# A change to a kernel

A Trainium2 kernel in raw Bass. Each change is traced through the code before it is run; then its result is given, and at the end why.

## The inputs

The reference program's inputs, by name, type and shape:

~~~text
L0_attn_x: float32 [4, 512, 128]
L0_attn_norm_w: float32 [2, 128]
L0_attn_in_proj_w: float32 [2, 512, 128]
L0_attn_conv_w: float32 [2, 256, 4]
L0_attn_conv_b: float32 [2, 256]
L0_attn_x_proj_w: float32 [2, 40, 256]
L0_attn_dt_w: float32 [2, 256, 8]
L0_attn_dt_b: float32 [2, 256]
L0_attn_A_log: float32 [2, 256, 16]
L0_attn_Dp: float32 [2, 256]
L0_attn_out_w: float32 [2, 128, 256]
L0_ffn_Wr: float32 [128, 8]
L0_ffn_br: float32 [8]
L0_ffn_W1: float32 [8, 128, 512]
L0_ffn_b1: float32 [8, 512]
L0_ffn_W2: float32 [8, 512, 128]
L0_ffn_b2: float32 [8, 128]
~~~

## The kernel

This version passes the check below. Parts that the changes do not touch are left out, as marked.

~~~python
from contextlib import ExitStack
import concourse.bass as bass
import numpy as np
from concourse import mybir
F32 = mybir.dt.float32
F32R = mybir.dt.float32r
ALU = mybir.AluOpType
ACT = mybir.ActivationFunctionType
AX = mybir.AxisListType
TABLES = "natural_log_exp_and_others"
D = 128
NB = 4
L = 512
E = 8
# ... lines 15 to 17 left out
TT = L // 128
EI = 256
ET = EI // 128
NS = 16
R = 8
KC = 4
NL = 2
CH = 64
NC = L // CH
UN = NC * ET
CW = NS * CH
# ... lines 29 to 33 left out
XW = 32 + 2 * NS
PACK_IN = [("in_w", 2 * EI), ("xp", ET * XW), ("conv_w", ET * KC), ("conv_b", ET), ("dt_b", ET),
           ("a_log", ET * NS), ("norm_w", 1), ("dt_w", EI)]
PACK_OUT = [("out_w", ET * D), ("dp", ET)]
# ... lines 38 to 45 left out
class Ffn:
# ... lines 47 to 49 left out
    def build(self):
# ... lines 51 to 57 left out
        with ExitStack() as ctx:
            def sb(name, shape, dtype=F32):
                return ctx.enter_context(nc.sbuf_tensor(f"{name}_{tag}", shape, dtype))
            def sem(name):
                return ctx.enter_context(nc.semaphore(f"{name}_{tag}"))
            ps = ctx.enter_context(nc.psum_tensor(f"ps_{tag}", [128, 8, 512], F32))
# ... lines 64 to 68 left out
            w = [sb("w1", [D, S1, 128]), sb("w2", [128, S1, D])]
# ... lines 70 to 72 left out
            b2 = sb("b2", [D, E])
            wr = sb("wr", [D, E])
# ... lines 75 to 78 left out
            xn = sb("xn", [D, NB, L])
            xh = sb("xn_high", [D, NB, L], F32R)
            xl = sb("xn_low", [D, NB, L], F32R)
            hf = sb("hidden", [128, RING, L])
            hh = sb("hidden_high", [128, RING, L], F32R)
            hl = sb("hidden_low", [128, RING, L], F32R)
            yb = sb("yb", [D, 2 * E, L])
            prod = sb("prod", [D, 2, L])
            acc = sb("acc", [D, L])
# ... lines 88 to 99 left out
            gh = sb("gates_high", [E, L], F32R)
            gl = sb("gates_low", [E, L], F32R)
# ... lines 102 to 156 left out
            with nc.Block() as block:
# ... lines 158 to 175 left out
                def _(pe):
# ... lines 177 to 187 left out
                    for t in range(G):
                        mm = pe.matmul(ps_logit[:, t * E:(t + 1) * E], xn[:, t // TT, (t % TT) * 128:(t % TT + 1) * 128], wr[:, :],
                                       start=True, stop=True)
                    mm.then_inc(s_log, 1)
# ... lines 192 to 211 left out
                    def gate_transposes(c):
                        pe.wait_ge(s_gtok, c + 1)
                        pe.sem_inc(s_passed, 1)
                        for t in range(TT):
                            mm = pe.transpose(ps_gT[:, t * 128:(t + 1) * 128], g_tok[:, t, :], ident[:, :])
                        mm.then_inc(s_gt, 1)
# ... lines 218 to 431 left out
class Mamba:
    def __init__(self, nc, x, ones, ident, dram):
        self.nc, self.x, self.ones, self.ident, self.dram = nc, x, ones, ident, dram
    def build(self):
        nc, x, dram, ones, ident = self.nc, self.x, self.dram, self.ones, self.ident
        PAIRS = NL * NB
        with ExitStack() as ctx:
            def sb(name, shape):
                return ctx.enter_context(nc.sbuf_tensor(name, shape, F32))
            def sem(name):
                return ctx.enter_context(nc.semaphore(name))
            ps = ctx.enter_context(nc.psum_tensor("ps_m", [128, 8, 512], F32))
            ps_v = [ps[:, 2 * et:2 * et + 2, :].rearrange("p b (n t) -> p (b n) t", t=CH) for et in range(ET)]
            ps_v_half = [[ps[:, 2 * et + b, :] for b in range(2)] for et in range(ET)]
            ps_uT = ps[0:CH, 4, 0:EI]
            ps_carry = ps[0:NS, 4, EI:2 * EI]
            bank_a, bank_b, bank_c = ps[:, 5, :], ps[:, 6, :], ps[:, 7, :]
            bank_of = (bank_b, bank_c)
            a = sb("a", [D, NB, L])
# ... lines 451 to 454 left out
            decay = sb("decay", [128, 2, ET, HC, NS, CH])
            decay0 = sb("decay0", [128, 2, ET, HC, NS])
            cb = sb("cb", [128, NC, NS, CH])
            g = [sb(f"g{p}", [CH + NS, NS, CH]) for p in range(2)]
            su = [sb(f"su{p}", [CH + NS, EI]) for p in range(2)]
            h = [sb(f"h{k}", [128, NS, CH]) for k in range(4)]
            hc = [sb(f"hc{k}", [128, NS, CH]) for k in range(4)]
            carry_in = sb("carry_in", [128, 2, NS])
            sq = sb("sq_m", [D, L])
            rs = sb("rs_m", [D, L])
            xr = sb("xr", [D, L])
            cv = [sb(f"cv{et}", [128, KC - 1 + L]) for et in range(ET)]
            conv = [sq, rs]
            sig = [sb(f"sig{et}", [128, L]) for et in range(ET)]
            xb = [sb(f"xb{p}", [128, ET, L]) for p in range(2)]
            sz = [sb(f"sz{p}", [128, ET, L]) for p in range(2)]
            u = [sb(f"u{p}", [128, ET, L]) for p in range(2)]
            bt = [sb(f"bt{p}", [CH, NC, NS]) for p in range(2)]
            dtc = sb("dtc", [CH + NS, L])
            dtr, csb, zeros = dtc[0:R, :], dtc[32:32 + NS, :], dtc[CH:CH + NS, 0:EI]
            mag, ex, lg = sq, rs, xr
            delta = sb("delta", [128, ET, L])
            aexp = sb("aexp", [128, ET * NS])
            aneg = [sb(f"aneg{p}", [128, ET * NS]) for p in range(2)]
            y = u
            ln_x, ln_sq, ln_rs = (lambda c, t=t: t[c // ET][:, c % ET, :] for t in (u, sz, xb))
            s_c = sem("m_constants_loaded")
            s_init = sem("m_fills_done")
            s_eps = sem("m_eps_filled")
            s_wi = sem("m_in_weights_loaded")
            s_wo = [sem(f"m_out_weights{p}_loaded") for p in range(2)]
            s_mean = sem("m_mean_ready")
            s_lnx = sem("m_centred_ready")
            s_lnsq = sem("m_ln_squares_ready")
            s_lnvar = sem("m_ln_variance_ready")
            s_lnlog = sem("m_ln_log_ready")
            s_lnrs = sem("m_ln_rstd_ready")
            s_a = sem("m_layernorm_ready")
            s_sq = sem("m_squares_ready")
            s_ms = sem("m_mean_square_ready")
            s_log = sem("m_log_ready")
            s_rs = sem("m_rstd_ready")
            s_xr = sem("m_normed_ready")
            s_xi = sem("m_inner_product_ready")
            s_cv = sem("m_inner_copied")
            s_z = sem("m_gate_product_ready")
            s_zc = sem("m_gate_copied")
            s_zs = sem("m_gate_sigmoid_step")
            s_zsig = sem("m_gate_sigmoid_ready")
            s_sz = sem("m_gate_silu_ready")
            s_tap0 = sem("m_conv_first_tap")
            s_cd = sem("m_conv_step")
# ... lines 507 to 513 stand in the diff
            s_ex = sem("m_dt_exp_ready")
            s_sp = sem("m_dt_log_and_relu_ready")
            s_sd = sem("m_softplus_step")
            s_delta = sem("m_delta_ready")
            s_u = sem("m_u_ready")
            s_al = sem("m_a_exp_ready")
            s_an = sem("m_a_ready")
            s_da = sem("m_decay_ready")
            s_d0 = sem("m_decay0_ready")
            s_d0c = sem("m_decay0_copied")
            s_cs_st = sem("m_c_stored")
            s_cb = [sem(f"m_c{c}_spread") for c in range(NC)]
            s_g = sem("m_kernel_ready")
            s_uT = sem("m_uT_ready")
            s_ca = sem("m_carry_product_ready")
            s_su = sem("m_scan_inputs_ready")
            s_v = sem("m_v_ready")
            s_ci = sem("m_carry_in_ready")
            s_cad = sem("m_carry_added")
            s_scan = sem("m_scan_done")
            s_hc = sem("m_hc_ready")
            s_y = sem("m_y_reduced")
            s_yd = sem("m_y_skip_added")
            s_yg = sem("m_y_gated")
            s_op = sem("m_out_product_ready")
            s_res = sem("m_residual_added")
            s_end = sem("m_x_updated")
            s_passed = {name: sem(f"m_wait_passed_{name}") for name in ("pe", "pool", "sp", "dve")}
            def wi(name, k=0, n=1, rows=128):
                at = COL_IN[name] + k
                return w_in[0:rows, at:at + n]
            def wo(p, name, k=0, n=1):
                at = COL_OUT[name] + k
                return w_out[p][:, at:at + n]
            def is0(i):
                return isinstance(i, int) and i == 0
            def pairs(eng, prologue, slot, epilogue):
                def body(i, p, prev, more):
                    for c in range(NC):
                        for et in range(ET):
                            slot(i, p, c, et, prev, more)
                prologue()
                body(0, 0, False, True)
                with eng.Fori(0, PAIRS // 2 - 1) as j:
                    body(j * 2 + 1, 1, True, True)
                    body(j * 2 + 2, 0, True, True)
                body(PAIRS - 1, 1, True, False)
                epilogue()
            with nc.Block() as block:
                @block.sync
                def _(sp):
                    sp.dma_start(kern[:, :], dram["kern"]).then_inc(s_c, 16)
                    for p in range(2):
                        sp.dma_start(g[p][CH:CH + NS, :, :], dram["carry_kern"]).then_inc(s_c, 16)
# ... lines 568 to 582 left out
                    def store_c(i):
                        sp.wait_ge(s_xpc, i * 3 + 2)
                        sp.sem_inc(s_passed["sp"], 1)
                        if not is0(i):
                            for k in range(NC):
                                sp.wait_ge(s_cb[k], i * 16)
                        sp.dma_start(dram["c_scratch"].rearrange("c n t -> n c t"),
                                     csb.rearrange("n (c t) -> n c t", t=CH)).then_inc(s_cs_st, 16)
                        sp.wait_ge(s_cs_st, i * 16 + 16)
                        sp.sem_inc(s_passed["sp"], 1)
                    def spread_c(i, k):
                        if not is0(i):
                            sp.wait_ge(s_hc, (i - 1) * UN + ET * (k + 1))
                        sp.dma_start(cb[:, k, :, :], dram["c_scratch"][k:k + 1, :, :].broadcast_to([128, NS, CH]))\
                          .then_inc(s_cb[k], 16)
                    def prologue():
                        load_in(0)
                        load_out(0, 0)
                        store_c(0)
                        load_in(1)
                        for k in range(NC):
                            spread_c(0, k)
                    def slot(i, p, c, et, prev, more):
                        if more and c == NC - 1 and et == 1:
                            load_out(i + 1, 1 - p)
                            store_c(i + 1)
                            for k in range(NC - 2):
                                spread_c(i + 1, k)
                            load_in(i + 2)
                            for k in range(NC - 2, NC):
                                spread_c(i + 1, k)
                    pairs(sp, prologue, slot, lambda: None)
                @block.tensor
                def _(pe):
# ... lines 617 to 647 stand in the diff
                        if c == 0:
                            pe.wait_ge(s_u, i * ET + ET)
                        pe.sem_inc(s_passed["pe"], 1)
# ... lines 651 to 661 stand in the diff
                        for c in range(NB):
                            pe.wait_ge(s_lnsq, c + 1)
# ... lines 664 to 674 stand in the diff
                    def slot(i, p, c, et, prev, more):
                        k, n = c * ET + et, i + 1
                        q = i * NC + c
                        if et == 0:
                            pe.wait_ge(s_su, q + 1)
                            pe.wait_ge(s_g, q + 1)
                            if c < NC - 1:
                                transposes(i, p, c + 1)
                                pe.matmul(ps_carry, g[c % 2][:, :, CH - 1], su[c % 2][:, :], start=True, stop=True).then_inc(s_ca, 1)
                            elif more:
                                transposes(n, 1 - p, 0)
                        if not (is0(i) and c == 0):
                            pe.wait_ge(s_scan, (q - 1) * ET + et + 1)
                        for b in range(2):
# ... lines 689 to 712 stand in the diff
                        if not is0(i):
                            act.wait_ge(s_delta, i * ET)
                        if not (isinstance(i, int) and i < NB):
                            act.wait_ge(s_res, i - NB + 1 if isinstance(i, int) else i - 2)
                        act.activation(sq[:, :].unsqueeze(1), a[:, bass.ds(i & (NB - 1), 1), :], ACT.Square).then_inc(s_sq, 1)
                    def rstd(i):
                        act.wait_ge(s_ms, i + 1)
# ... lines 720 to 729 stand in the diff
                            act.wait_ge(s_xb, i * ET)
                        act.activation(conv[et][:, :], cv[et][:, 0:L], ACT.Identity, scale=wi("conv_w", et * KC), bias=wi("conv_b", et))\
                           .then_inc(s_tap0, 1)
                    def a_exp(i):
                        act.wait_ge(s_wi, i * 16 + 16)
                        act.activation(aexp[:, :], wi("a_log", 0, ET * NS), ACT.Exp).then_inc(s_al, 1)
                    def sigmoid(dst, src, step, count):
                        act.activation(dst, src, ACT.Exp, scale=-1.0).then_inc(step, 1)
                        act.wait_ge(step, count + 1)
                        act.activation(dst, dst, ACT.Ln, bias=1.0).then_inc(step, 1)
                        act.wait_ge(step, count + 2)
                        return act.activation(dst, dst, ACT.Exp, scale=-1.0)
# ... lines 742 to 764 stand in the diff
                        act.wait_ge(s_dtp, i * ET + et + 1)
                        if et:
                            act.wait_ge(s_delta, i * ET + et)
                        act.activation(mag[:, :], bank_of[et], ACT.Abs, bias=wi("dt_b", et)).then_inc(s_mag, 1)
                        act.wait_ge(s_mag, i * ET + et + 1)
                        act.activation(ex[:, :], mag[:, :], ACT.Exp, scale=-1.0).then_inc(s_ex, 1)
                        act.wait_ge(s_ex, i * ET + et + 1)
                        act.activation(lg[:, :], ex[:, :], ACT.Ln, bias=1.0).then_inc(s_sp, 1)
                        if et == 0 and not is0(i):
                            act.wait_ge(s_da, i * 2 * ET * NS)
                            act.wait_ge(s_u, i * ET)
                        act.activation(delta[:, et, :], bank_of[et], ACT.Relu, bias=wi("dt_b", et)).then_inc(s_sp, 1)
                    def decays(i, p, half, first, last):
                        for m in range(first, last):
                            et, n = m // NS, m % NS
                            act.activation(decay[:, half, et, :, n, :],
                                           delta[:, et, half * L // 2:(half + 1) * L // 2].rearrange("p (c t) -> p c t", t=CH),
                                           ACT.Exp, scale=aneg[p][:, m:m + 1]).then_inc(s_da, 1)
                    def scan_inputs(i, p, c):
                        act.wait_ge(s_uT, i * NC + c + 1)
                        if c:
                            act.wait_ge(s_ca, i * (NC - 1) + c)
                        if not (is0(i) and c < 2):
                            act.wait_ge(s_v, (i * NC + c - 1) * ET)
                        act.activation(su[c % 2][0:CH, :], ps_uT, ACT.Copy)
                        carried = zeros if c == 0 else ps_carry
                        act.activation(su[c % 2][CH:CH + NS, :], carried, ACT.Copy).then_inc(s_su, 1)
                    def prologue():
                        act.preload_act_table_set(TABLES)
                        act.wait_ge(s_init, 3)
                        act.wait_ge(s_eps, 1)
                        def ln_squares(c):
                            act.wait_ge(s_lnx, c + 1)
                            act.activation(ln_sq(c), ln_x(c), ACT.Square).then_inc(s_lnsq, 1)
                        def ln_rstd(first, last):
                            for c in range(first, last):
                                act.wait_ge(s_lnvar, c + 1)
                                act.activation(ln_rs(c), ps[:, c, :], ACT.Ln, bias=eps[:, 0:1]).then_inc(s_lnlog, 1)
                            for c in range(first, last):
                                act.wait_ge(s_lnlog, c + 1)
                                act.activation(ln_rs(c), ln_rs(c), ACT.Exp, scale=-0.5).then_inc(s_lnrs, 1)
                        ln_squares(0)
                        ln_rstd(0, 1)
                        act.wait_ge(s_a, 1)
                        squares(0)
# ... lines 810 to 822 stand in the diff
                        copy_b(0, 0)
                        for et in range(ET):
                            softplus(0, et)
                        scan_inputs(0, 0, 0)
                        act.wait_ge(s_delta, ET)
                        act.wait_ge(s_an, 1)
                        decays(0, 0, 0, 0, ET * NS)
                        squares(1)
                        rstd(1)
                    second = [8, 5, 8, 3, 3, 5]
                    first = {11: 8, 12: 8, 13: 8, 14: 8}
                    def slot(i, p, c, et, prev, more):
                        k, n = c * ET + et, i + 1
                        if et == 0:
                            if c < NC - 1:
# ... lines 838 to 862 stand in the diff
                            decays(i, p, 1, sum(second[:k]), sum(second[:k + 1]))
                        if more and k in first:
                            if k == 11:
                                act.wait_ge(s_an, n + 1)
                                act.wait_ge(s_scan, i * UN + UN // 2)
                            done = sum(v for s, v in first.items() if s < k)
                            act.wait_ge(s_delta, n * ET + 1 + done // NS)
                            decays(n, 1 - p, 0, done, done + first[k])
                        if more and k == 12:
                            squares(n + 1)
                        if more and k == 14:
                            rstd(n + 1)
                    pairs(act, prologue, slot, lambda: None)
                @block.gpsimd
                def _(pool):
                    def kernel_of(i, p, c):
                        if c == 0:
                            pool.wait_ge(s_xpc, i * 3 + 3)
                        if not (is0(i) and c < 2):
                            pool.wait_ge(s_v, (i * NC + c - 1) * ET)
                        if c > 1:
                            pool.wait_ge(s_ca, i * (NC - 1) + c - 1)
                        elif c == 0 and not is0(i):
                            pool.wait_ge(s_ca, i * (NC - 1))
                        pool.tensor_tensor(g[c % 2][0:CH, :, :], kern[:, :].unsqueeze(1).broadcast_to([CH, NS, CH]),
                                           bt[p][:, c, :].unsqueeze(2).broadcast_to([CH, NS, CH]), ALU.mult).then_inc(s_g, 1)
                    def first_decays(i, half):
                        pool.wait_ge(s_da, (i * 2 + half + 1) * ET * NS)
                        pool.sem_inc(s_passed["pool"], 1)
                        d0 = decay[:, half, :, :, :, 0].rearrange("p e c n -> p (e c n)")
                        pool.tensor_copy(decay0[:, half, :, :, :].rearrange("p e c n -> p (e c n)"), d0).then_inc(s_d0c, 1)
                        pool.wait_ge(s_d0c, i * 2 + half + 1)
                        pool.sem_inc(s_passed["pool"], 1)
                        pool.memset(d0, 0.0).then_inc(s_d0, 1)
# ... lines 897 to 903 left out
                    def prologue():
                        pool.memset(zeros, 0.0).then_inc(s_init, 1)
                        pool.wait_ge(s_init, 1)
                        for et in range(ET):
                            pool.memset(cv[et][:, 0:KC - 1], 0.0).then_inc(s_init, 1)
# ... lines 909 to 912 left out
                    def slot(i, p, c, et, prev, more):
                        if et == 1:
                            if c < NC - 2:
                                kernel_of(i, p, c + 2)
                            elif more:
# ... lines 918 to 921 left out
                        if et == 0 and c == NC - 1 and more:
                            first_decays(i + 1, 0)
                    pairs(pool, prologue, slot, lambda: None)
                @block.vector
                def _(dve):
                    def normed(i):
                        dve.wait_ge(s_rs, i + 1)
                        dve.wait_ge(s_wi, i * 16 + 16)
                        dve.scalar_tensor_tensor(xr[:, :].unsqueeze(1), a[:, bass.ds(i & (NB - 1), 1), :], wi("norm_w"),
                                                 rs[:, :].unsqueeze(1), ALU.mult, ALU.mult).then_inc(s_xr, 1)
                    def convolution(i, et):
                        def tap(k):
                            def op():
                                if k == 1:
                                    dve.wait_ge(s_tap0, i * ET + et + 1)
                                else:
                                    dve.wait_ge(s_cd, (i * ET + et) * (KC - 1) + k - 1)
                                dve.scalar_tensor_tensor(conv[et][:, :], cv[et][:, k:k + L], wi("conv_w", et * KC + k), conv[et][:, :],
                                                         ALU.mult, ALU.add).then_inc(s_cd, 1)
                            return op
                        return [tap(k) for k in range(1, KC)]
                    def inner_silu(i, p, et):
                        dve.wait_ge(s_cs, i * ET + et + 1)
                        dve.tensor_tensor(xb[p][:, et, :], conv[et][:, :], sig[et][:, :], ALU.mult).then_inc(s_xb, 1)
                    def gate_silu(i, p, et):
                        dve.wait_ge(s_zsig, i * ET + et + 1)
                        dve.tensor_tensor(sz[p][:, et, :], sz[p][:, et, :], sig[et][:, :], ALU.mult).then_inc(s_sz, 1)
                    def negative_a(i, p):
                        dve.wait_ge(s_al, i + 1)
                        if not (isinstance(i, int) and i < 2):
                            dve.wait_ge(s_da, (i - 1) * 2 * ET * NS)
                        dve.tensor_scalar(aneg[p][:, :], aexp[:, :], -1.0, None, ALU.mult).then_inc(s_an, 1)
                    def softplus(i, p, et):
# ... lines 955 to 962 left out
                        def power2():
                            dve.wait_ge(s_sd, n + 2)
                            dve.tensor_tensor(mag[:, :], mag[:, :], ex[:, :], ALU.mult).then_inc(s_sd, 1)
                        def power1():
                            dve.wait_ge(s_sd, n + 3)
                            dve.scalar_tensor_tensor(mag[:, :], mag[:, :], -0.5, ex[:, :], ALU.add, ALU.mult).then_inc(s_sd, 1)
                        def power0():
                            dve.wait_ge(s_sd, n + 4)
                            dve.scalar_tensor_tensor(mag[:, :], mag[:, :], 1.0, ex[:, :], ALU.add, ALU.mult).then_inc(s_sd, 1)
                        def choose():
                            dve.wait_ge(s_sd, n + 5)
                            dve.wait_ge(s_sp, (i * ET + et) * 2 + 1)
                            dve.sem_inc(s_passed["dve"], 1)
                            dve.copy_predicated(lg[:, :], sig[et][:, :].bitcast(mybir.dt.uint32), mag[:, :]).then_inc(s_sd, 1)
                        def add_relu():
                            dve.wait_ge(s_sd, n + 6)
                            dve.wait_ge(s_sp, (i * ET + et) * 2 + 2)
                            dve.tensor_tensor(delta[:, et, :], delta[:, et, :], lg[:, :], ALU.add).then_inc(s_delta, 1)
                        def times_x():
                            dve.wait_ge(s_delta, i * ET + et + 1)
                            dve.tensor_tensor(u[p][:, et, :], delta[:, et, :], xb[p][:, et, :], ALU.mult).then_inc(s_u, 1)
                        return [small, power3, power2, power1, power0, choose, add_relu, times_x]
                    def reduce_states(i, p, k):
                        c, et = k // ET, k % ET
                        dve.wait_ge(s_hc, (i * NC + c) * ET + et + 1)
                        dve.tensor_reduce(y[p][:, et, c * CH:(c + 1) * CH], hc[(c % 2) * ET + et][:, :, :].rearrange("p n t -> p t n"),
                                          AX.X, ALU.add).then_inc(s_y, 1)
                    def gated_output(i, p):
                        for et in range(ET):
                            dve.wait_ge(s_y, (i * NC + NC - 1) * ET + et + 1)
                            dve.wait_ge(s_wo[p], (i // 2) * 16 + 16 if isinstance(i, int) else (i >> 1) * 16 + 16)
                            dve.scalar_tensor_tensor(xb[p][:, et, :], xb[p][:, et, :], wo(p, "dp", et), y[p][:, et, :], ALU.mult, ALU.add)\
                               .then_inc(s_yd, 1)
                        for et in range(ET):
# ... lines 997 to 1003 stand in the diff
                    CONV_SLOTS = (2, 3)
                    PLUS_SLOTS = (9, 10, 11, 12)
                    def prologue():
                        dve.memset(eps[:, :], EPS).then_inc(s_eps, 1)
                        for c in range(NB):
                            dve.wait_ge(s_mean, c + 1)
                            dve.tensor_tensor(ln_x(c), x[:, c, :], ps[:, c, :], ALU.subtract).then_inc(s_lnx, 1)
                        def normalise(c):
                            dve.wait_ge(s_lnx, c + 1)
                            dve.wait_ge(s_lnrs, c + 1)
                            dve.tensor_tensor(a[:, c, :], ln_x(c), ln_rs(c), ALU.mult).then_inc(s_a, 1)
                        normalise(0)
                        dve.wait_ge(s_a, 1)
                        normed(0)
                        for c in range(1, NB):
                            normalise(c)
                        for et in range(ET):
                            for op in convolution(0, et):
                                op()
                        negative_a(0, 0)
                        for et in range(ET):
                            inner_silu(0, 0, et)
                        for et in range(ET):
                            for op in softplus(0, 0, et):
                                op()
                        normed(1)
                    def slot(i, p, c, et, prev, more):
                        k, n = c * ET + et, i + 1
                        un = i * UN + k
                        half, ch = c // HC, c % HC
                        carries = i * (UN - ET) + k - ET
                        between = []
                        if more and k in CONV_SLOTS:
                            between = convolution(n, CONV_SLOTS.index(k))
                        if more and k in PLUS_SLOTS:
                            between = softplus(n, 1 - p, PLUS_SLOTS.index(k) // 2)
                            between = between[:4] if PLUS_SLOTS.index(k) % 2 == 0 else between[4:]
                        def step_between():
                            if between:
                                between.pop(0)()
                        if c:
                            dve.wait_ge(s_ci, carries + 1)
                            dve.wait_ge(s_v, un + 1)
                            dve.tensor_tensor(ps_v[et][:, :, 0], ps_v[et][:, :, 0], carry_in[:, et, :], ALU.add).then_inc(s_cad, 1)
                        step_between()
                        if ET <= k + 1 < UN:
                            c2, e2 = (k + 1) // ET, (k + 1) % ET
                            if k + 1 == UN // 2:
                                dve.wait_ge(s_d0, i * 2 + 2)
                            dve.wait_ge(s_scan, un)
                            dve.tensor_tensor(carry_in[:, e2, :], decay0[:, c2 // HC, e2, c2 % HC, :], h[(k - 1) % 4][:, :, CH - 1], ALU.mult)\
                               .then_inc(s_ci, 1)
                        step_between()
                        if k >= BEHIND:
                            reduce_states(i, p, k - BEHIND)
                        elif prev:
                            reduce_states(i - 1, 1 - p, UN + k - BEHIND)
                        if c:
                            dve.wait_ge(s_cad, carries + 1)
                        step_between()
                        if k % (UN // 2) == 0:
                            dve.wait_ge(s_d0, i * 2 + half + 1)
                        dve.wait_ge(s_v, un + 1)
                        if not (is0(i) and c < 2):
                            dve.wait_ge(s_hc, un - 3)
                        dve.tensor_tensor_scan(h[k % 4][:, :, :].rearrange("p n t -> p (n t)"),
                                               decay[:, half, et, ch, :, :].rearrange("p n t -> p (n t)"),
                                               ps_v[et].rearrange("p n t -> p (n t)"), 0.0, ALU.mult, ALU.add).then_inc(s_scan, 1)
                        while between:
# ... lines 1073 to 1079 stand in the diff
                        if more and k == 6:
                            negative_a(n, 1 - p)
                        if k in (8, 9):
                            gate_silu(i, p, k - 8)
                        if more and k == 15:
                            if not (isinstance(i, int) and i == PAIRS - 2):
                                normed(n + 1)
                    def epilogue():
                        for k in range(UN - BEHIND, UN):
                            reduce_states(PAIRS - 1, 1, k)
                        gated_output(PAIRS - 1, 1)
                        residual(PAIRS - 1)
                        dve.wait_ge(s_res, PAIRS)
                        dve.tensor_tensor(x[:, :, :], x[:, :, :], a[:, :, :], ALU.add).then_inc(s_end, 1)
                        dve.wait_ge(s_end, 1)
                    pairs(dve, prologue, slot, epilogue)
def macaron(nc, dram):
    with ExitStack() as ctx:
        x = ctx.enter_context(nc.sbuf_tensor("x_res", [D, NB, L], F32))
        ones = ctx.enter_context(nc.sbuf_tensor("ones", [128, 128], F32))
        ident = ctx.enter_context(nc.sbuf_tensor("ident", [128, 128], F32))
        Ffn(nc, x, ones, ident, dram["x"], None, dram, "f1").build()
        Mamba(nc, x, ones, ident, dram).build()
        Ffn(nc, x, ones, ident, None, dram["out"], dram, "f2").build()
def kernel(**inputs):
    import concourse.bacc as _bacc
    from concourse.bass_utils import run_bass_kernel_spmd as _run
    f = {k.replace("L0_attn_", "m_").replace("L0_ffn_", "f_"): np.asarray(v) for k, v in inputs.items()}
    lay = np.ascontiguousarray
    arrays = {
        "x": lay(f["m_x"].reshape(NB, L, D).transpose(2, 0, 1)),
        "w1": lay(f["f_W1"].reshape(E, D, FT, 128).transpose(1, 0, 2, 3).reshape(D, S1, 128)),
        "w2": lay(f["f_W2"].reshape(E, FT, 128, D).transpose(2, 0, 1, 3).reshape(128, S1, D)),
        "b1": lay(f["f_b1"].reshape(S1, 128).T),
# ... lines 1114 to 1119 left out
    xp = f["m_x_proj_w"].transpose(0, 2, 1)
    dt_w = np.zeros((NL, 128, EI), np.float32)
    dt_w[:, :R, :] = f["m_dt_w"].transpose(0, 2, 1)
    parts = {
        "in_w": f["m_in_proj_w"].transpose(0, 2, 1),
        "xp": tiles(np.concatenate([xp[:, :, :R], np.zeros((NL, EI, 32 - R), np.float32), xp[:, :, R + NS:], xp[:, :, R:R + NS]], axis=2)),
        "out_w": tiles(f["m_out_w"].transpose(0, 2, 1)),
# ... lines 1127 to 1131 left out
        "norm_w": f["m_norm_w"].reshape(NL, D, 1),
        "dt_w": dt_w,
# ... lines 1134 to 1137 left out
    arrays["ones"] = np.full((128, 128), 1.0 / D, np.float32)
# ... lines 1139 to 1142 left out
    arrays["carry_kern"] = (np.eye(NS)[:, :, None] * BETA ** (t + 1.0)[None, None, :]).astype(np.float32)
    nc = _bacc.Bacc("TRN2", target_bir_lowering=False, num_devices=1)
    dram = {n: nc.dram_tensor(f"in_{n}", v.shape, F32, kind="ExternalInput").ap() for n, v in arrays.items()}
    dram["out"] = nc.dram_tensor("out_x", (D, NB, L), F32, kind="ExternalOutput").ap()
    dram["c_scratch"] = nc.dram_tensor("c_scratch", (NC, NS, CH), F32, kind="Internal").ap()
# ... lines 1148 to 1150 left out
~~~

## The check

Each version is built for the chip and then run in the instruction-level simulator with its race detector on. The run must end, and the outputs must be finite and agree with the reference within bounds. A version can fail by a data race, a semaphore race, a deadlock, NaN or inf, wrong values, a read of memory that it has not written, or a refusal by the build. The simulator fills memory that was never written with NaN and refuses most reads of bytes that still belong to an earlier tile. The race detector takes semaphore waits and drains, with what follows from them, as order. Queue order serves between TensorE's matmuls and transposes, except in the row-tile case below; on another engine it does not order a compute instruction's write after an earlier compute instruction's read, whatever the distance. It also counts as data races, when nothing orders them, two engines on one PSUM bank and 32-partition quadrant, reads included; two matmuls from different row tiles of one tiling mode into one bank and quadrant; and two Pool instructions in which different Q7 cores both read or both write the same 16 partitions, the cores being counted from each operand's start partition. A wait on an engine's compute instruction covers its earlier compute instructions. Most reads of SBUF or PSUM bytes last written under another tensor's name are refused, padding included.

## Change 1, to the kernel above

~~~diff
--- before.py
+++ after.py
@@ -507,7 +507,8 @@
             s_cst = sem("m_conv_sigmoid_step")
             s_cs = sem("m_conv_sigmoid_ready")
             s_xb = sem("m_inner_silu_ready")
-            s_xp = sem("m_x_products_ready")
+            s_dc = sem("m_dt_c_products_ready")
+            s_bp = sem("m_b_products_ready")
             s_xpc = sem("m_x_products_copied")
             s_dtp = sem("m_dt_product_ready")
             s_mag = sem("m_dt_magnitude_ready")
@@ -617,31 +618,29 @@
                     def mean_square(i):
                         pe.wait_ge(s_sq, i + 1)
                         pe.matmul(bank_a, ones[:, :], sq[:, :], start=True, stop=True).then_inc(s_ms, 1)
-                    def inner_products(i):
+                    def inner_product(i, et):
                         pe.wait_ge(s_wi, i * 16 + 16)
                         pe.wait_ge(s_xr, i + 1)
-                        for et in range(ET):
-                            pe.matmul(bank_of[et], wi("in_w", et * 128, 128), xr[:, :], start=True, stop=True).then_inc(s_xi, 1)
-                    def gate_products(i):
-                        for et in range(ET):
-                            pe.wait_ge(s_cv, i * ET + et + 1)
-                            pe.matmul(bank_of[et], wi("in_w", EI + et * 128, 128), xr[:, :], start=True, stop=True).then_inc(s_z, 1)
-                    def dt_c_products(i, p):
-                        pe.wait_ge(s_xb, i * ET + ET)
-                        pe.wait_ge(s_zc, i * ET + ET)
-                        for et in range(ET):
-                            mm = pe.matmul(bank_c[0:32 + NS, :], wi("xp", et * XW, 32 + NS), xb[p][:, et, :], start=(et == 0), stop=(et == ET - 1))
-                        mm.then_inc(s_xp, 1)
+                        pe.matmul(bank_of[et], wi("in_w", et * 128, 128), xr[:, :], start=True, stop=True).then_inc(s_xi, 1)
+                    def gate_product(i, et):
+                        pe.wait_ge(s_cv, i * ET + et + 1)
+                        pe.matmul(bank_of[et], wi("in_w", EI + et * 128, 128), xr[:, :], start=True, stop=True).then_inc(s_z, 1)
+                    def dt_c_product(i, p, et):
+                        pe.wait_ge(s_xb, i * ET + et + 1)
+                        if et == 0:
+                            pe.wait_ge(s_zc, i * ET + 1)
+                        pe.matmul(bank_b[0:32 + NS, :], wi("xp", et * XW, 32 + NS), xb[p][:, et, :], start=(et == 0), stop=(et == ET - 1))\
+                          .then_inc(s_dc, 1)
                     def b_products(i, p):
                         for k in range(NC):
                             for et in range(ET):
                                 mm = pe.matmul(bank_a[0:CH, k * NS:(k + 1) * NS], xb[p][:, et, k * CH:(k + 1) * CH],
                                                wi("xp", et * XW + 32 + NS, NS), start=(et == 0), stop=(et == ET - 1))
-                        mm.then_inc(s_xp, 1)
-                    def dt_products(i):
+                        mm.then_inc(s_bp, 1)
+                    def dt_product(i, et):
                         pe.wait_ge(s_xpc, i * 3 + 2)
-                        for et in range(ET):
-                            pe.matmul(bank_of[et], wi("dt_w", et * 128, 128, R), dtr, start=True, stop=True).then_inc(s_dtp, 1)
+                        pe.wait_ge(s_zc, i * ET + ET)
+                        pe.matmul(bank_of[et], wi("dt_w", et * 128, 128, R), dtr, start=True, stop=True).then_inc(s_dtp, 1)
                     def transposes(i, p, c):
                         if not (is0(i) and c == 0):
                             pe.wait_ge(s_su, i * NC + c)
@@ -651,11 +650,10 @@
                         for et in range(ET):
                             mm = pe.transpose(ps_uT[:, et * 128:(et + 1) * 128], u[p][:, et, c * CH:(c + 1) * CH], ident[:, :])
                         mm.then_inc(s_uT, 1)
-                    def out_products(i, p):
-                        for et in range(ET):
-                            pe.wait_ge(s_yg, i * ET + et + 1)
-                            mm = pe.matmul(bank_a, wo(p, "out_w", et * D, D), sz[p][:, et, :], start=(et == 0), stop=(et == ET - 1))
-                        mm.then_inc(s_op, 1)
+                    def out_product(i, p, et):
+                        pe.wait_ge(s_yg, i * ET + et + 1)
+                        pe.matmul(bank_a, wo(p, "out_w", et * D, D), sz[p][:, et, :], start=(et == 0), stop=(et == ET - 1))\
+                          .then_inc(s_op, 1)
                     def prologue():
                         for c in range(NB):
                             pe.matmul(ps[:, c, :], ones[:, :], x[:, c, :], start=True, stop=True).then_inc(s_mean, 1)
@@ -664,11 +662,15 @@
                             pe.matmul(ps[:, c, :], ones[:, :], ln_sq(c), start=True, stop=True).then_inc(s_lnvar, 1)
                             if c == 0:
                                 mean_square(0)
-                        inner_products(0)
-                        gate_products(0)
-                        dt_c_products(0, 0)
+                        for et in range(ET):
+                            inner_product(0, et)
+                        for et in range(ET):
+                            gate_product(0, et)
+                        for et in range(ET):
+                            dt_c_product(0, 0, et)
                         b_products(0, 0)
-                        dt_products(0)
+                        for et in range(ET):
+                            dt_product(0, et)
                         transposes(0, 0, 0)
                         pe.wait_ge(s_xpc, 3)
                         mean_square(1)
@@ -689,24 +691,24 @@
                             mm = pe.matmul(ps_v_half[et][b], su[c % 2][:, et * 128:(et + 1) * 128],
                                            g[c % 2][:, b * NS // 2:(b + 1) * NS // 2, :], start=True, stop=True)
                         mm.then_inc(s_v, 1)
-                        if more and k == 0:
-                            inner_products(n)
-                        if prev and k == 3:
-                            out_products(i - 1, 1 - p)
-                        if more and k == 3:
-                            gate_products(n)
-                        if more and k == 6:
-                            dt_c_products(n, 1 - p)
-                        if more and k == 7:
+                        if more and k in (0, 1):
+                            inner_product(n, k)
+                        if more and k in (2, 5):
+                            gate_product(n, k // 5)
+                        if prev and k in (3, 4):
+                            out_product(i - 1, 1 - p, k - 3)
+                        if more and k in (6, 7):
+                            dt_c_product(n, 1 - p, k - 6)
+                        if more and k in (8, 9):
+                            dt_product(n, k - 8)
+                        if more and k == 10:
                             if prev:
                                 pe.wait_ge(s_res, i)
                             b_products(n, 1 - p)
-                        if more and k == 8:
-                            dt_products(n)
                         if more and k == 13:
                             pe.wait_ge(s_xpc, n * 3 + 3)
                             mean_square(n + 1)
-                    pairs(pe, prologue, slot, lambda: out_products(PAIRS - 1, 1))
+                    pairs(pe, prologue, slot, lambda: [out_product(PAIRS - 1, 1, et) for et in range(ET)])
                 @block.scalar
                 def _(act):
                     def squares(i):
@@ -720,10 +722,9 @@
                         act.activation(rs[:, :], bank_a, ACT.Ln, bias=eps[:, 0:1]).then_inc(s_log, 1)
                         act.wait_ge(s_log, i + 1)
                         act.activation(rs[:, :], rs[:, :], ACT.Exp, scale=-0.5).then_inc(s_rs, 1)
-                    def copy_inner(i):
-                        for et in range(ET):
-                            act.wait_ge(s_xi, i * ET + et + 1)
-                            act.activation(cv[et][:, KC - 1:KC - 1 + L], bank_of[et], ACT.Copy).then_inc(s_cv, 1)
+                    def copy_inner(i, et):
+                        act.wait_ge(s_xi, i * ET + et + 1)
+                        act.activation(cv[et][:, KC - 1:KC - 1 + L], bank_of[et], ACT.Copy).then_inc(s_cv, 1)
                     def first_tap(i, et):
                         act.wait_ge(s_cv, i * ET + et + 1)
                         if et == 0 and not is0(i):
@@ -742,23 +743,22 @@
                     def conv_sigmoid(i, et):
                         act.wait_ge(s_cd, (i * ET + et + 1) * (KC - 1))
                         sigmoid(sig[et][:, :], conv[et][:, :], s_cst, (i * ET + et) * 2).then_inc(s_cs, 1)
-                    def copy_gates(i, p, prev):
+                    def copy_gate(i, p, et, prev):
                         if prev:
-                            act.wait_ge(s_op, i - 1)
-                        for et in range(ET):
-                            act.wait_ge(s_z, i * ET + et + 1)
-                            act.activation(sz[p][:, et, :], bank_of[et], ACT.Copy).then_inc(s_zc, 1)
+                            act.wait_ge(s_op, (i - 1) * ET)
+                        act.wait_ge(s_z, i * ET + et + 1)
+                        act.activation(sz[p][:, et, :], bank_of[et], ACT.Copy).then_inc(s_zc, 1)
                     def gate_sigmoid(i, p, et):
                         act.wait_ge(s_zc, i * ET + et + 1)
                         sigmoid(sig[et][:, :], sz[p][:, et, :], s_zs, (i * ET + et) * 2).then_inc(s_zsig, 1)
                     def copy_x_products(i, p):
-                        act.wait_ge(s_xp, i * 2 + 1)
-                        act.activation(dtr, bank_c[0:R, :], ACT.Copy).then_inc(s_xpc, 1)
+                        act.wait_ge(s_dc, i * ET + ET)
+                        act.activation(dtr, bank_b[0:R, :], ACT.Copy).then_inc(s_xpc, 1)
                         if not is0(i):
                             act.wait_ge(s_cs_st, i * 16)
-                        act.activation(csb, bank_c[32:32 + NS, :], ACT.Copy).then_inc(s_xpc, 1)
+                        act.activation(csb, bank_b[32:32 + NS, :], ACT.Copy).then_inc(s_xpc, 1)
                     def copy_b(i, p):
-                        act.wait_ge(s_xp, i * 2 + 2)
+                        act.wait_ge(s_bp, i + 1)
                         act.activation(bt[p][:, :, :], bank_a[0:CH, 0:NC * NS].rearrange("p (c n) -> p c n", n=NS), ACT.Copy)\
                            .then_inc(s_xpc, 1)
                     def softplus(i, et):
@@ -810,13 +810,15 @@
                         for c in range(1, NB):
                             ln_squares(c)
                         rstd(0)
-                        copy_inner(0)
+                        for et in range(ET):
+                            copy_inner(0, et)
                         for et in range(ET):
                             first_tap(0, et)
                         ln_rstd(1, NB)
                         act.wait_ge(s_a, NB)
                         a_exp(0)
-                        copy_gates(0, 0, False)
+                        for et in range(ET):
+                            copy_gate(0, 0, et, False)
                         for et in range(ET):
                             conv_sigmoid(0, et)
                         copy_x_products(0, 0)
@@ -838,25 +840,23 @@
                                 scan_inputs(i, p, c + 1)
                             elif more:
                                 scan_inputs(n, 1 - p, 0)
-                        if more and k == 1:
-                            copy_inner(n)
-                            for e2 in range(ET):
-                                first_tap(n, e2)
-                        if more and k == 3:
-                            conv_sigmoid(n, 0)
-                        if more and k == 4:
-                            conv_sigmoid(n, 1)
+                        if more and k in (1, 2):
+                            copy_inner(n, k - 1)
+                            first_tap(n, k - 1)
+                        if more and k in (3, 4):
+                            conv_sigmoid(n, k - 3)
+                        if more and k in (5, 6):
+                            copy_gate(n, 1 - p, k - 5, prev)
                         if more and k == 5:
-                            copy_gates(n, 1 - p, prev)
                             a_exp(n)
-                        if more and k == 7:
+                        if more and k == 8:
                             copy_x_products(n, 1 - p)
                         if k in (7, 8):
                             gate_sigmoid(i, p, k - 7)
-                        if more and k == 9:
-                            copy_b(n, 1 - p)
                         if more and k in (9, 10):
                             softplus(n, k - 9)
+                        if more and k == 11:
+                            copy_b(n, 1 - p)
                         if k < len(second):
                             if k == 0 and not is0(i):
                                 act.wait_ge(s_scan, i * UN)
@@ -997,7 +997,7 @@
                             dve.wait_ge(s_yd, i * ET + et + 1)
                             dve.tensor_tensor(sz[p][:, et, :], xb[p][:, et, :], sz[p][:, et, :], ALU.mult).then_inc(s_yg, 1)
                     def residual(i):
-                        dve.wait_ge(s_op, i + 1)
+                        dve.wait_ge(s_op, i * ET + ET)
                         at = bass.ds(i & (NB - 1), 1)
                         dve.tensor_tensor(a[:, at, :], a[:, at, :], bank_a.unsqueeze(1), ALU.add).then_inc(s_res, 1)
                     BEHIND = 3
@@ -1073,7 +1073,7 @@
                             step_between()
                         if prev and k == BEHIND - 1:
                             gated_output(i - 1, 1 - p)
-                        if prev and k == 4:
+                        if prev and k == 5:
                             residual(i - 1)
                         if more and k in (4, 5):
                             inner_silu(n, 1 - p, k - 4)
~~~

### Trace

1. Hunks in order.
- Semaphores: `s_xp` becomes `s_dc` and `s_bp`.
- PE helpers are split per `et`. `dt_c_product` moves from `bank_c` (bank 7) to `bank_b` (bank 6), waits `s_zc >= i*ET+1` at et 0 and increments `s_dc` per matmul. `b_products` increments `s_bp`. `dt_product` gains `s_zc >= i*ET+ET`.
- `out_product` increments `s_op` per matmul.
- The PE prologue loops over the split helpers.
- PE slots: inner k 0,1; gate k 2,5; out k 3,4; dt_c k 6,7; dt k 8,9; b k 10.
- ACT: `copy_inner` and `copy_gate` are split, the latter waiting `s_op >= (i-1)*ET`. `copy_x_products` reads `bank_b`. `copy_b` waits `s_bp`.
- The ACT prologue loops over the split helpers.
- ACT slots: copy_inner with first_tap k 1,2; copy_gate k 5,6; copy_x k 8; copy_b k 11, now after softplus.
- DVE: `residual` waits `i*ET+ET` and moves to k 5.

2. Counts. ET=2, NC=8, UN=16, PAIRS=8.
- `s_op` gains 2 per pair. `residual(0)` waits 2 and `residual(7)` waits 16, each the stop matmul of its pair.
- `copy_gate(n)` with `prev` waits `(n-1)*2`. For n=2 that is 2, the end of out_product(0), the last reader of `sz[0]`. For n=7 it is 12, the end of pair 5, which uses `sz[1]`.
- `s_dc >= 2i+2` is the second matmul of the group, and `s_bp >= i+1` comes once per pair.
- `s_xpc` keeps the order dtr, csb, bt: 3i+1, 3i+2, 3i+3.
- Each of the three semaphores has PE as its only incrementer. The Trainium skill, PSUM — Partial Sum Buffer, states that matmuls start and complete in program order, so each value names one matmul. It warns that the increment must sit on the matmul itself, which `.then_inc` does here.

3. Bank 6, one pair n.
- inner(n,0) writes at PE k0; copy_inner reads after `s_xi`.
- gate(n,0) waits `s_cv >= 2n+1`; copy_gate reads after `s_z`.
- dt_c(n,0) waits `s_zc >= 2n+1`, which is that copy.
- copy_x reads rows 0:8 and 32:48 after `s_dc`.
- dt(n,0) waits `s_xpc >= 3n+2`, which covers both reads.
- ACT softplus(n,0) reads after `s_dtp`.
- inner(n+1,0) waits `s_xr >= n+2`. That comes from `normed(n+1)`, after `s_rs` from rstd(n+1) at ACT k14, which covers the softplus at k9.
- Can another `start=True` clear the dt_c group between k6 and k7? The matmuls in between go to banks 0-4, and dt(n,0) comes at k8. The accumulation survives.

4. Bank 7. inner(n,1) at k1, then gate(n,1) at k5 after `s_cv >= 2n+2`, then copy_gate(n,1) at ACT k6. dt(n,1) needs that copy finished, and the new `pe.wait_ge(s_zc, i * ET + ET)` gives it. Softplus(n,1) at ACT k10 is covered as in step 3.

5. Bank 5 (`bank_a`).
- mean_square(n+1) at PE k13 waits `s_xpc >= 3n+3`, which is copy_b(n) at ACT k11.
- rstd(n+1) reads at ACT k14. In the next body, out_product at k3 follows inner at k0, whose `s_xr` wait descends from that rstd.
- In the last body `more` is false and inner is absent. PE k0 waits `s_su` from scan_inputs(7,0), issued at ACT k14 of body 6 before rstd(8). PE k2 waits `s_su` for c=1, issued at ACT k0 of body 7, after rstd(8). That covers out_product(6) at k3.
- The group spans k3 and k4 with only banks 0-4 written between. Residual reads at DVE k5, and b_products at k10 waits `s_res >= i`.
- The epilogue's out_product(7) waits `s_yg`, a later DVE instruction than residual(6).

6. `xr` is also `lg`. gate(n,1) reads `xr` at PE k5, and ACT writes `lg` at k9 after `s_dtp`, a later matmul. `normed(n+1)` at DVE k15 follows add_relu's read of `lg`; its `s_rs` wait follows decays at ACT k11-14, which waited on `s_delta`.

7. `conv = [sq, rs]`.
- first_tap(n,0) writes `sq`, last read by mean_square(n). That matmul precedes inner(n,0), which copy_inner waited on.
- first_tap(n,1) moves to k2 and writes `rs`, read by `normed(n)`. The chain `s_xr`, `s_xi`, `s_cv` orders it.
- `mag` and `ex` overwrite these at k9, after `s_dtp`. dt_c(n,1) waited `s_xb >= 2n+2`, the last read of conv.

8. `bt[p]` is written at ACT k11. Its earlier reader is Pool kernel_of(n-2), two bodies back, ordered through `s_g`, PE and `s_bp`. kernel_of(n,0) waits `3n+3` and is needed only at PE k0 of the next body. The Pool branch under `elif more` is left out.

9. `dtr` and `csb` are written at ACT k8. The previous dt matmuls precede the `s_dc` matmul on PE. `csb` keeps its `s_cs_st` wait. `store_c` still waits `3i+2`.

10. `sig[et]`. conv_sigmoid(n,et) at k3 and k4 is read by inner_silu at DVE k4 and k5. gate_sigmoid writes `sig[0]` at k7 without a direct `s_xb` wait. Did moving copy_x from k7 to k8 remove its cover?
- Before the change, copy_x at k7 waited `s_xp`, which followed `s_xb >= 2n+2`, ahead of gate_sigmoid(i,0).
- Now ACT must learn of inner_silu(n,0), issued at the end of DVE k4, some other way. At ACT k6 (c=3), scan_inputs(c=4) waits `s_uT` for transposes(4) and `s_ca >= 7i+4`, both issued at PE k6 before v(k6). It also waits `s_v >= (8i+3)*2`, which is v(k5).
- Before those, PE waited at k5 for `s_scan >= (q-1)*2+2` with c=2: 16i+4, the scan of k3. PE's k6 `s_scan` wait comes after the transposes and the carry matmul.
- `s_g` for c=3 comes from Pool's `kernel_of` at k3, whose own waits are on `s_v` and `s_ca` only.
- copy_gate(n,1) at k6 waits on gate(n,1), issued at PE k5, so it gives scan k3 again. `s_op` reaches gated_output two pairs back.
- gate_sigmoid waits `s_zc` of pair i, which is old. The decays at k1-5 have no printed wait, and the wait at k0 is on the previous pair's scans.
- dt_c(n,0), the matmul that waits `s_xb >= 2n+1`, comes at the end of PE k6. ACT first waits on anything after it at k8.
- So ACT's latest knowledge of DVE at k7 is scan k3. The write `act.activation(dst, src, ACT.Exp, scale=-1.0)` into `sig[0]` is unordered against the read `sig[et][:, :]` in inner_silu(n,0). This first occurs in body 0, with n=1.
- `sig[1]` at k8 follows copy_x's `s_dc >= 2n+2`, which covers it.

11. Deadlock. gate(n,0) at PE k2 needs ACT k1, and gate(n,1) at k5 needs ACT k2. dt_c at k6 needs ACT k5 and DVE k4. dt at k8 needs copy_x at ACT k8, which needs PE k7; ACT's scan_inputs at k8 needs only the start of PE k8. Softplus at k9 and k10 needs PE k8 and k9. DVE k2 needs first_tap at ACT k1, and k3 needs k2. No cycle forms.

12. Counts, banks and liveness close. One order is lost: gate_sigmoid(0,0) writing `sig[0]` at ACT k7 against DVE's inner_silu(1,0) read. No printed wait chain links them on any schedule, so the detector should report a data race in the first body, before any value check.

Verdict before the run: it fails with a data race (chance of passing: 10 in 100).

### Result

The version failed with a data race.

~~~text
RaceCondition: Single-core race (core 0)
WRITE(sig0) without proper synchronization with prior op READ(sig0) which is DVE instruction #386, but this WRITE is only synchronized with DVE instructions through #381.
Prior Instruction I-5800 : DVE TensorTensor wait:S[m_conv_sigmoid_ready]>=3 out=[dt.float32@xb1_set:[[1024, 128], [1, 512]]] in=[dt.float32@sq_m_set:[[512, 128], [1, 512]], dt.float32@sig0_set:[[512, 128], [1, 512]]] op=AluOpType.mult  update:S[m_inner_silu_ready]++1
Current Instruction I-4276 : ACT Activation wait:S[m_gate_copied]>=1 out=[dt.float32@sig0_set:[[512, 128], [1, 512]]] in=[dt.float32@sz0_set:[[1024, 128], [1, 512]], 0, -1, 0] func=ActivationFunctionType.Exp  update:S[m_gate_sigmoid_step]++1
~~~

## Trying a fix

Step 10 found this fault: the READ(sig0) is `inner_silu(1, 1, 0)` (`m_inner_silu_ready`), the WRITE is the first Exp of `gate_sigmoid(0, 0, 0)`, waiting `m_gate_copied` for 1. ACT knows DVE only through #381, not #386. A direct `s_xb` wait before the write supplies the order.

~~~diff
--- before.py
+++ after.py
@@ -853,4 +853,6 @@
                             copy_x_products(n, 1 - p)
                         if k in (7, 8):
+                            if more:
+                                act.wait_ge(s_xb, n * ET + k - 6)
                             gate_sigmoid(i, p, k - 7)
                         if more and k in (9, 10):
~~~

At k7 and k8 ACT waits for 2n+1 and 2n+2, exactly `inner_silu(n, 0)` and `inner_silu(n, 1)`. DVE issues them at k4 and k5, needing ACT only through k4 and no later gate sigmoid, so no cycle forms. DVE alone increments `s_xb`. The last body has no such read and skips the wait. `xb` reuse at DVE k4 stays ordered by the `s_ci` wait. The remaining risk is a hidden order through left-out lines, such as the weight reload after the moved `b_products`. Chance of passing: 86 in 100.

The patched version passed the check.

The run confirms that the patched version has no reported race, deadlock or wrong value; it was not run on a chip. The wait cures the fault and undoes no part of the change. It gives up the overlap of `gate_sigmoid` at `k == 7` with `inner_silu(n, 0)`. At `k == 8` it adds no order, since `s_dc` already gives it. The forecast's worry about the weight reload rests on left-out lines, and no race appeared there.

## Why change 1 failed

The deciding rule comes from the check: a write after another engine's read needs an order that semaphore waits and drains give, with what follows from them. `if k in (7, 8): gate_sigmoid` also stands in the passing kernel. There `copy_x_products` ran just before it at `k == 7` and waited on `s_xp`, raised by a matmul behind the wait `s_xb >= i * ET + ET`.

A chip is exposed too. The Trainium skill, Trainium Architecture — The Big Picture, says engines synchronize only through semaphores, so `xb` could be formed from overwritten `sig0` (not run).

The trace in hindsight. Step 10 decided it, with the pair, the body and the lost cover all named before the run.

Step 8 is false in "two bodies back". `bt` for pair n is written in body n-1, and `kernel_of(n-2)` last reads it at k 11 (c=5 calls c+2=7) of body n-2, one body back. The ordering it gives still holds. Step 8 also rested on the left-out Pool branch.

The patched version keeps every other line of the change, so the simulator found no race or deadlock in the accesses of steps 3 to 9 and 11.

To carry over. When a call is moved to a later slot in a hand-synchronized engine loop, list the instructions that used to follow it on that engine and check whether any relied on its wait. For a reused buffer such as `sig`, trace a wait chain from each write back to the other engine's last read.
